# A change to a kernel

A Trainium2 kernel in raw Bass. Each change is traced through the code before it is run; then its result is given, and at the end why.

## The inputs

The reference program's inputs, by name, type and shape:

~~~text
x: float32 [4, 256, 128]
ctx_768: float32 [4, 512, 96]
g_xattn: float32 [2]
g_ffn: float32 [2]
L0_xattn_Wq: float32 [128, 128]
L0_xattn_bq: float32 [128]
L0_xattn_Wk: float32 [96, 128]
L0_xattn_bk: float32 [128]
L0_xattn_Wv: float32 [96, 128]
L0_xattn_bv: float32 [128]
L0_ffn_w_gate: float32 [352, 128]
L0_ffn_w_up: float32 [352, 128]
L0_ffn_w_down: float32 [128, 352]
L1_xattn_Wq: float32 [128, 128]
L1_xattn_bq: float32 [128]
L1_xattn_Wk: float32 [96, 128]
L1_xattn_bk: float32 [128]
L1_xattn_Wv: float32 [96, 128]
L1_xattn_bv: float32 [128]
L1_xattn_W1: float32 [128, 256]
L1_xattn_b1: float32 [256]
L1_xattn_W2: float32 [256, 128]
L1_xattn_b2: float32 [128]
L1_ffn_Wr: float32 [128, 8]
L1_ffn_W1: float32 [8, 128, 512]
L1_ffn_b1: float32 [8, 512]
L1_ffn_W2: float32 [8, 512, 128]
L1_ffn_b2: float32 [8, 128]
~~~

## The kernel

This version passes the check below. Parts that the changes do not touch are left out, as marked.

~~~python
from contextlib import ExitStack
import concourse.bass as bass
from concourse import mybir
ALU = mybir.AluOpType
ACT = mybir.ActivationFunctionType
AX_X = mybir.AxisListType.X
F32 = mybir.dt.float32
BF16 = mybir.dt.bfloat16
I32 = mybir.dt.int32
U32 = mybir.dt.uint32
P = 128
B, LQ, D = 4, 256, 128
LK, DT = 512, 96
NT = LQ // P
NC = LK // P
H, DH = 16, 8
HG, NG = 4, 4
# ... lines 18 to 20 left out
T = B * LQ
TILES = T // P + E - 1
# ... lines 23 to 26 left out
REGION = T
EPS = 1e-5
Q_PARTS = [2, 1, 0, 1, 0, 0]
K_PARTS = [0, 1, 2, 0, 1, 0]
STACK = len(Q_PARTS) * DH
FILL = 112
# ... lines 33 to 41 stand in the diff
        (1.5, "w_norm"), (5.5, "s0"), (10.5, "w_magic"), (7.5, "v0"), (7.5, "pT0"), (11, "w_add"), (11, "pv0"),
        (14, "w_sub"), (13.5, "k1"), (13, "s1"), (14.5, "w_out"), (18, "k1_rest"), (17.5, "v1"), (15.5, "pT1"),
        (17.5, "k1_mid"), (17.5, "pv1"), (18, "w_turn"), (21.5, "k1_last"), (29.5, "k1_store")],
    "B": [
        (19.5, "b_stat"), (22, "b_ln"), (23, "xq_amax"), (23, "xq_inv"), (25, "xq_exp"), (25, "xq_magic"),
        (25, "xq_add"), (25, "xq_sub"), (28, "xqT"), (27.5, "b12"), (30, "gate0"), (32, "up0"), (35, "gate1"),
        (32.5, "hq_amax0"), (32.5, "hq_inv0"), (36, "up1"), (35.5, "hq_exp0"), (35.5, "hq_magic0"),
        (35.5, "hq_add0"), (35.5, "hq_sub0"), (38, "hq_amax1"), (38, "hq_inv1"), (41, "hq_exp1"), (41, "hq_magic1"),
        (41, "hq_add1"), (41.9, "hq_sub1"), (45, "hqT0"), (47, "down0"), (49, "hqT1"), (51, "down1"),
        (52.5, "c_stat"), (54, "c_ln"), (56, "cT"), (57, "q1"), (57, "q1_rest"), (59, "q1_mid"), (61, "q1_last"),
        (62.5, "q1_store")],
    "C": [
# ... lines 54 to 64 left out
        (105.5, "nT3"), (106, "n_move3"), (109.5, "e3_0"), (110.5, "e3_1"), (111.5, "e3_2"), (112.5, "e3_3"),
        (113.5, "e3_4"), (114.5, "e3_5"), (115, "e3_6"), (116.5, "e3_7"), (118, "values3"), (98, "x2b"),
        (87, "live"), (121, "oT0"), (123, "oT1"), (125, "outT"), (128, "w1"), (130, "w2"), (131.5, "d_stat"),
# ... lines 68 to 88 left out
    def after(self, b, name):
        return self.sem, b * len(self.names) + self.at[name]
# ... lines 91 to 103 left out
K_PARTS_MADE, Q_PARTS_MADE = ["k1r", "k1c"], ["q1r", "q1c"]
B_PE = ["xqT", "cT", "q1"]
B_ACT = ["xqT", "c_ln0", "c_ln1", "cT", "q1", "q1a"]
# ... lines 107 to 113 left out
T_DVE = (["orc0", "o0", "orc1", "o1", "x3"] + ln_names("d")
# ... lines 115 to 117 left out
T_POOL = root_names("d") + ["tokens"]
def flamingo_kernel(nc, a):
    out = a["out"]
    with ExitStack() as ctx:
        def sb(name, shape, dt=F32):
            return ctx.enter_context(nc.sbuf_tensor(name, shape, dt))
# ... lines 124 to 129 left out
        row_dram = nc.dram_tensor("row_dram", (E * REGION + P, PAY), F32, kind="Internal").ap()
# ... lines 131 to 133 left out
        onesb = sb("onesb", [P, P], BF16)
# ... lines 135 to 174 left out
        k1p = sb("k1p", [P, 3 * LK], BF16)
# ... lines 176 to 206 left out
        xqT = sb("xqT", [P, LQ])
# ... lines 208 to 217 left out
        ks = sb("ks", [ROWS, NG * HG * LK], BF16)
# ... lines 219 to 237 left out
        ou = sb("ou", [P, NG * LQ])
        orc = sb("orc", [P, NT * H])
        o1 = sb("o1", [P, LQ])
        oT = sb("oT", [P, LQ])
# ... lines 242 to 247 stand in the diff
        lrank = sb("lrank", [P, NT * E])
        lfirst = sb("lfirst", [P, NT])
        onehot = sb("onehot", [P, NT * E], BF16)
        lsub = sb("lsub", [P, NT * E])
        lexp = sb("lexp", [P, NT * E])
        lsum = sb("lsum", [P, NT])
        pmax = sb("pmax", [P, NT])
# ... lines 255 to 271 left out
        exp_i = sb("exp_i", [P, 2 * TILES], I32)
        o = TILES * (PAY + D)
        xg = pT[:, 0:TILES * PAY]
        eo = pT[:, TILES * PAY:o]
        xgT = pT[:, o:o + XT_RING * P]
# ... lines 277 to 284 stand in the diff
        psB = pb("psB", [P, 2 * 512])
        psC = pb("psC", [P, 512])
        psD = pb("psD", [P, 512])
        psG = pb("psG", [P, 512])
        psX = pb("psX", [P, 512])
        ape, aact = Steps(sem("a_pe"), A_PE), Steps(sem("a_act"), A_ACT)
        adve, apool = Steps(sem("a_dve"), A_DVE), Steps(sem("a_pool"), A_POOL)
        bpe, bact = Steps(sem("b_pe"), B_PE), Steps(sem("b_act"), B_ACT)
# ... lines 293 to 297 left out
        apt, aat = by_tile("a_pe_tile", "s", "pT", "pv"), by_tile("a_act_tile", "p", "pT")
# ... lines 299 to 303 left out
        k1_parts, k1_mid = Steps(sem("k1_parts_made"), K_PARTS_MADE), Steps(sem("k1_mid_made"), ["k1b"])
# ... lines 305 to 312 left out
        tdve, tpool = Steps(sem("tail_dve"), T_DVE), Steps(sem("tail_pool"), T_POOL)
# ... lines 314 to 319 left out
        kp_stored, qp_stored = sem("kp_stored"), sem("qp_stored")
# ... lines 321 to 326 left out
        blank_ready, rows_blank, rows_scattered = sem("blank_ready"), sem("rows_blank"), sem("rows_scattered")
# ... lines 328 to 335 left out
        e_xT, e_act, e_out = sem("e_xT"), sem("e_act"), sem("e_out")
        w1_slot_loaded = [sem(f"w1_slot_loaded{u}") for u in range(W1_RING)]
        bias_dve2, b1_ready = sem("tile_bias_dve"), sem("tile_bias_ready")
        def r3(ap, n):
            return ap.rearrange("p (n i) -> p n i", n=n)
# ... lines 341 to 369 left out
        def load_parts(sp, b, dst, dram, g, w):
            n = len(Q_PARTS)
            src = dram[b * n * P:(b + 1) * n * P, :].rearrange("(r h) m -> r h m", h=H)[:, g * HG:(g + 1) * HG, :]
            sp.dma_start(r3(stacked(dst, g, w, FIRST, FILL), HG), src).then_inc(qk_loaded[g], 16)
        def load_rows(sp):
            def row_of(k):
                return sp.value_load(exp_i[0:1, bass.ds(k + TILES, 1)], min_val=0, max_val=E * REGION)
            sp.wait_ge(plan_dve, PLAN)
            for k in range(TILES):
                row = row_of(k)
                if k == 0:
                    sp.wait_ge(rows_scattered, 16 * B * NT)
                sp.dma_start(xg[:, k * PAY:(k + 1) * PAY], row_dram[bass.ds(row, P), :]).then_inc(rows_loaded[k], 16)
        @block.sync
        def _(sp):
            def load(dst, src, loaded):
                if len(src.shape) == 1:
                    src = src.rearrange("(a d) -> a d", a=1) if dst.shape[0] == 1 else src.rearrange("(d a) -> d a", a=1)
                sp.dma_start(dst, src).then_inc(loaded, 16)
# ... lines 389 to 394 left out
            sp.wait_ge(pad_ready, 1)
# ... lines 396 to 411 left out
            sp.wait_ge(*ape.after(0, "ctxT"))
# ... lines 413 to 415 left out
            load(r3(x_in[:, LQ:B * LQ], (B - 1) * NT), a["x"][1:B].rearrange("b (t p) d -> p (b t) d", p=P),
# ... lines 417 to 423 left out
            sp.wait_ge(ones_done, 1)
            sp.wait_ge(stacks_cleared, 3)
            sp.dma_start(r3(ks[FILL:ROWS, :], H),
                         ones_rows[:, :].rearrange("s (o m) -> s o m", o=1).broadcast_to([3, H, LK])
                         ).then_inc(ks_ones, 16)
            sp.dma_start(w2e[:, :].rearrange("p (e c d) -> p (e c) d", e=E, d=D),
                         a["L1_ffn_W2"].rearrange("e (c p) d -> p (e c) d", p=P)).then_inc(ew_loaded, 16)
            def ctxT(b):
                if 0 < b < B - 1:
                    sp.wait_ge(*ape.after(b, "ctxT"))
                    load_ctx(sp, b + 1)
            def k1_store(b):
                sp.wait_ge(*k1_parts.after(b, "k1c"))
                p = r3(k1p[:, :], 3)
                store_parts(sp, b, k_parts, (p, p[:, 0:2, :], p[:, 0:1, :]), LK, kp_stored)
            def q1_store(b):
                sp.wait_ge(*q1_parts.after(b, "q1c"))
                p = r3(q1p[:, :], 3)
# ... lines 442 to 454 stand in the diff
                def f(b):
                    sp.wait_ge(*copied.after(b, f"g{g}"))
                    sp.dma_start(stacked(qs, g, LQ, FILL, ROWS),
                                 nmT[:, g * LQ:(g + 1) * LQ]).then_inc(nm_loaded[g], 16)
                return f
            def experts_in(b):
                if b == 0:
                    sp.wait_ge(bias_dve, 4)
                    for s, part in enumerate((b12a, b12b, b12c)):
                        sp.dma_start(b_rows[s:s + 1, :], part).then_inc(b_rows_loaded, 16)
# ... lines 465 to 469 left out
            load_rows(sp)
            sp.wait_ge(out_scattered, 16 * TILES)
        def mm(o, l, r, start=True, stop=True, **k):
            return nc.tensor.matmul(o, l, r, start=start, stop=stop, **k)
        def mm4(o, l, r, start=True, stop=True):
            for j in range(4):
                last = nc.tensor.matmul(o[32 * j:32 * j + 32, :], l[:, 32 * j:32 * j + 32], r, start=start, stop=stop,
                                        skip_group_check=True)
            return last
        def transposes(o, i, n, w=P):
# ... lines 480 to 485 stand in the diff
                return lambda f: s.__setitem__(name, f)
            @step("ctxT")
            def _(b):
                pe.wait_ge(ctx_loaded, 16 * b + 16)
# ... lines 490 to 497 left out
            def _(b):
# ... lines 499 to 501 left out
                mm4(psX[:, :], wk1[:, :], ctxT[:, :]).then_inc(*kv_pe.step(b, "k1"))
# ... lines 503 to 518 left out
            def _(b):
                pe.wait_ge(*aact.after(b, "a_ln1"))
                transposes(psD, ln_a, NT).then_inc(*ape.step(b, "aT"))
            @step("q0")
            def _(b):
                if b == 0:
                    pe.wait_ge(wqk_act, 4)
                pe.wait_ge(*aact.after(b, "aT"))
                mm(psD[0:DT + 1, 0:LQ], wqk[:, :], lnT[:, :]).then_inc(*ape.step(b, "q0"))
            for t in range(NT):
                @step(f"s{t}")
                def _(b, t=t):
                    if b == 0:
                        pe.wait_ge(v_pad, 1)
                    pe.wait_ge(*aact.after(b, "q0"))
# ... lines 534 to 541 left out
                def _(b, t=t):
# ... lines 543 to 546 left out
                    last.then_inc(*apt[t].step(b, f"pv{t}"))
# ... lines 548 to 560 left out
            def _(b):
                if b:
                    pe.wait_ge(*bact.after(b - 1, "q1a"))
                pe.wait_ge(*rpool.after(b, "xq_out"))
                transposes(psG, xq, NT).then_inc(*bpe.step(b, "xqT"))
            for t in range(NT):
                @step(f"gate{t}")
                def _(b, t=t):
                    if b == 0:
                        pe.wait_ge(set_act, 3)
                    pe.wait_ge(*bact.after(b, "xqT"))
                    if t and b:
                        pe.wait_ge(*bdt[0].after(b, "h0"))
                    mm4(b_bank(b, t)[:, 0:FI], xqT[:, t * P:(t + 1) * P], guT[:, 0:FI]).then_inc(*bpt[t].step(b, f"gate{t}"))
                @step(f"up{t}")
                def _(b, t=t):
                    pe.wait_ge(*bdt[t].after(b, f"u{t}"))
                    mm4(b_bank(b, t)[:, 0:FI], xqT[:, t * P:(t + 1) * P], guT[:, FI:2 * FI]).then_inc(*bpt[t].step(b, f"up{t}"))
# ... lines 579 to 596 left out
            def _(b):
                pe.wait_ge(*bact.after(b, "c_ln1"))
                transposes(psG, ln_c, NT).then_inc(*bpe.step(b, "cT"))
            @step("q1")
            def _(b):
                pe.wait_ge(*bact.after(b, "cT"))
                mm4(psG[:, 0:LQ], wq1[:, :], ln_cT[:, :]).then_inc(*bpe.step(b, "q1"))
            for g in range(NG):
                for i in range(8):
                    @step(f"s{g}_{i}")
                    def _(b, g=g, i=i):
# ... lines 608 to 617 left out
                        mm(psB[:, (n % 2) * 512:(n % 2) * 512 + 512],
                           stacked(qs, g, LQ, 0, FILL)[:, j * LQ + t * P:j * LQ + (t + 1) * P],
                           stacked(ks, g, LK, 0, FILL)[:, j * LK:(j + 1) * LK]).then_inc(*scores.step(b, f"s{g}_{i}"))
# ... lines 621 to 671 left out
            for t in range(NT):
                @step(f"oT{t}")
                def _(b, t=t):
                    if t and b < B - 1:
                        pe.wait_ge(*tdve.after(b, "o0"))
                    elif t:
                        pe.wait_ge(*adt[1].after(b, "x11"))
                    else:
                        pe.wait_ge(*ou_ready.after(b, "g3"))
                        if b:
                            pe.wait_ge(*tdve.after(b - 1, "count"))
                        else:
                            pe.wait_ge(*kv_act.after(B - 1, "v1"))
# ... lines 685 to 689 left out
            def _(b):
                pe.wait_ge(*tdve.after(b, "o1"))
                transposes(psX, o1, NT).then_inc(*tpe.step(b, "outT"))
            @step("w1")
            def _(b):
                if b == 0:
                    pe.wait_ge(w_loaded, 16 * 6)
                pe.wait_ge(*tact.after(b, "outT"))
                for c in range(2):
                    last = mm4(psX[:, c * LQ:(c + 1) * LQ], ff_w1[:, c * D:(c + 1) * D], oT[:, :])
                last.then_inc(*tpe.step(b, "w1"))
            @step("w2")
            def _(b):
# ... lines 703 to 707 left out
                last.then_inc(*tpe.step(b, "w2"))
            @step("dT")
            def _(b):
# ... lines 711 to 713 left out
                last.then_inc(*tpe.step(b, "dT"))
            @step("logit")
            def _(b):
                pe.wait_ge(*tact.after(b, "dT"))
                for t in range(NT):
                    last = mm(psX[:, t * E:(t + 1) * E], dT[:, t * P:(t + 1) * P], wr[:, :])
                last.then_inc(*tpe.step(b, "logit"))
            @step("rank")
            def _(b):
                pe.wait_ge(*tdve.after(b, "lsub"))
# ... lines 724 to 729 left out
                last.then_inc(*tpe.step(b, "rank"))
            return s
        def slot(x, u, w, ring=TILES):
            u = u % ring
            return x[:, u * w:(u + 1) * w]
# ... lines 735 to 740 left out
        def down_bank(k):
            return (psC[:, 0:D], psG[:, 0:D])[k % 2]
        def tile_expert(pe, k):
            return pe.value_load(exp_i[0:1, bass.ds(k, 1)], min_val=0, max_val=E - 1)
        def pe_turn(pe, k):
# ... lines 746 to 748 left out
            nc.tensor.transpose(turn_bank(k), slot(xg, k, PAY)[:, 0:D], ident[:, :]).then_inc(e_turned, 1)
# ... lines 750 to 759 left out
        def pe_down(pe, k, e):
            if k >= 2:
                pe.wait_ge(e_out, k - 1)
            mm(down_bank(k), onesb[0:3, :], b_rows[:, bass.ds(e * (F + D) + F, D)], True, False)
            for c in range(FC):
                pe.wait_ge(e_act, FC * k + c + 1)
                last = mm(down_bank(k), slot(ehT, k, F, H_RING)[:, c * P:(c + 1) * P], w2e[:, bass.ds(e * F + c * D, D)], False,
# ... lines 767 to 769 left out
        def _(pe):
# ... lines 771 to 773 left out
            nc.tensor.transpose(psX[:, 0:P], wq0[:, :], ident[:, :]).then_inc(wqk_pe, 1)
            nc.tensor.transpose(psG[:, 0:DT + 1], wk0[:, :], ident[0:DT + 1, 0:DT + 1]).then_inc(wqk_pe, 1)
            pe.wait_ge(wqk_act, 2)
            mm(psX[:, 0:DT + 1], wqT[:, :], wkT[:, :]).then_inc(wqk_pe, 1)
            mm(psG[0:DT + 1, 0:1], wkT[:, :], bq[:, 0:1]).then_inc(wqk_pe, 1)
            s = pe_steps(pe)
            v1_step = s["v1"]
            def v1(b):
                if b == 0:
                    pe.wait_ge(consts, CONSTS)
                    pe.wait_ge(perm_ready, 3)
                    pe.wait_ge(b12_loaded, 32)
                    for c in range(FC):
                        nc.tensor.transpose(psB[:, 520 + c * E:520 + (c + 1) * E], b12[:, c * P:(c + 1) * P],
                                            ident[0:E, 0:E])
# ... lines 789 to 799 stand in the diff
            for k in range(TILES):
                if k + 2 < TILES:
                    pe_turn(pe, k + 2)
                if k + 1 < TILES:
                    pe_up(pe, k + 1)
# ... lines 805 to 807 left out
        def act_ln(act, b, p, n, src, dst, steps, pool):
            act.wait_ge(*pool.after(b, f"{p}_shift"))
            for t in range(NT):
                o = n * NT + t
                nc.scalar.activation(dst(t), src(t), ACT.Identity, bias=shift[:, o:o + 1],
                                     scale=rstd[:, o:o + 1]).then_inc(*steps.step(b, f"{p}_ln{t}"))
        def act_steps(act):
# ... lines 815 to 820 left out
            def _(b):
                act_ln(act, b, "a", 0, tile(x_in, b * LQ), tile(ln_a), aact, apool)
            @step("b_ln")
            def _(b):
                if b:
                    act.wait_ge(*rpool.after(b - 1, "xq_norm"))
                act_ln(act, b, "b", 1, tile(x1_all, b * LQ), tile(ln_b), ract, rpool)
            @step("c_ln")
            def _(b):
# ... lines 830 to 836 stand in the diff
                act.wait_ge(*ape.after(b, "ctxT"))
                if b:
                    act.wait_ge(*kv_pe.after(b - 1, "v1"))
                nc.scalar.copy(ctxT[0:DT, :], psD[0:DT, :]).then_inc(*aact.step(b, "ctxT"))
            @step("v0")
            def _(b):
# ... lines 843 to 846 left out
                nc.scalar.copy(v0[:, :], psX[:, :]).then_inc(*kv_act.step(b, "v0"))
            @step("k1")
            def _(b):
                act.wait_ge(*kv_pe.after(b, "k1"))
                if b:
                    act.wait_ge(*k1_parts.after(b - 1, "k1r"))
                    act.wait_ge(kp_stored, 48 * b)
                nc.scalar.copy(k1T[:, :], psX[:, :]).then_inc(*kv_act.step(b, "k1"))
                nc.scalar.copy(k1p[:, 0:LK], psX[:, :]).then_inc(*kv_act.step(b, "k1a"))
            @step("k1_mid")
            def _(b):
                act.wait_ge(*k1_parts.after(b, "k1r"))
                nc.scalar.copy(k1p[:, LK:2 * LK], k1r[:, :]).then_inc(*k1_mid.step(b, "k1b"))
# ... lines 860 to 864 left out
            def _(b):
                act.wait_ge(*kv_pe.after(b, "v1"))
                nc.scalar.copy(v_all[:, b * NC * D:(b + 1) * NC * D],
                               psX[:, :]).then_inc(*kv_act.step(b, "v1"))
            @step("aT")
            def _(b):
                act.wait_ge(*ape.after(b, "aT"))
                nc.scalar.copy(lnT[:, :], psD[:, 0:LQ]).then_inc(*aact.step(b, "aT"))
            @step("q0")
            def _(b):
                act.wait_ge(*ape.after(b, "q0"))
                if b == 0:
                    act.wait_ge(wqk_act, 4)
                nc.scalar.activation(q0T[:, :], psD[0:DT + 1, 0:LQ], ACT.Identity, bias=bqs[0:DT + 1, 0:1],
                                     scale=float(D) ** -0.5).then_inc(*aact.step(b, "q0"))
# ... lines 880 to 913 left out
            def _(b):
                act.wait_ge(*bpe.after(b, "xqT"))
                nc.scalar.copy(xqT[:, :], psG[:, 0:LQ]).then_inc(*bact.step(b, "xqT"))
            @step("cT")
            def _(b):
                act.wait_ge(*bpe.after(b, "cT"))
                nc.scalar.copy(ln_cT[:, :], psG[:, 0:LQ]).then_inc(*bact.step(b, "cT"))
            @step("q1")
            def _(b):
                act.wait_ge(*bpe.after(b, "q1"))
                if b == 0:
                    act.wait_ge(bqs_ready, 1)
                if b:
                    act.wait_ge(*q1_parts.after(b - 1, "q1r"))
                    act.wait_ge(qp_stored, 48 * b)
                for dst, name in ((q1T[:, :], "q1"), (q1p[:, 2 * LQ:3 * LQ], "q1a")):
                    nc.scalar.activation(dst, psG[:, 0:LQ], ACT.Identity, bias=bqs[:, 1:2],
                                         scale=float(DH) ** -0.5).then_inc(*bact.step(b, name))
            for g in range(NG):
# ... lines 933 to 943 left out
                        nc.scalar.activation(pT[:, o:o + 512], psA[:, (i % 2) * 512:(i % 2) * 512 + 512],
                                             ACT.Exp).then_inc(*probs.step(b, f"e{g}_{i}"))
                @step(f"values{g}")
                def _(b, g=g):
# ... lines 948 to 955 stand in the diff
                act.wait_ge(*tpe.after(b, "outT"))
                nc.scalar.copy(oT[:, :], psX[:, 0:LQ]).then_inc(*tact.step(b, "outT"))
            @step("w1")
            def _(b):
                act.wait_ge(*tpe.after(b, "w1"))
                for c in range(2):
                    nc.scalar.activation(hT[:, c * LQ:(c + 1) * LQ], psX[:, c * LQ:(c + 1) * LQ], ACT.Relu,
                                         bias=ff_b1[:, c:c + 1]).then_inc(*tact.step(b, f"h{c}"))
            @step("dT")
            def _(b):
                act.wait_ge(*tpe.after(b, "dT"))
                nc.scalar.copy(dT[:, :], psX[:, 0:LQ]).then_inc(*tact.step(b, "dT"))
            @step("route")
            def _(b):
                act.wait_ge(*tdve.after(b, "lsub"))
                nc.scalar.activation(lexp[:, :], lsub[:, :], ACT.Exp).then_inc(*tact.step(b, "lexp"))
            return s
        def w1_load(act, k):
            e = act.value_load(exp_i[0:1, bass.ds(k, 1)], min_val=0, max_val=E - 1)
            act.dma_start(slot(w1s, k, F, W1_RING), a["L1_ffn_W1"][bass.ds(e, 1)].rearrange("o d f -> (o d) f")
                          ).then_inc(w1_slot_loaded[k % W1_RING], 16)
        def act_tile(act, k):
            for c in range(FC):
                if c % 2 == 0:
                    act.wait_ge(e_up, 2 * k + c // 2 + 1)
                nc.scalar.activation(slot(ehT, k, F, H_RING)[:, c * P:(c + 1) * P], up_bank(k, c), ACT.Gelu,
# ... lines 982 to 985 left out
        def _(act):
            def load(dst, src, loaded):
                act.dma_start(dst, src).then_inc(loaded, 16)
            load(r3(x_in[:, 0:LQ], NT), a["x"][0].rearrange("(t p) d -> p t d", p=P), x_loaded)
            load(wq0[:, :], a["L0_xattn_Wq"], wq_loaded)
            act.wait_ge(wqk_pe, 1)
            nc.scalar.copy(wqT[:, :], psX[:, 0:P]).then_inc(wqk_act, 1)
            act.wait_ge(wqk_pe, 2)
            nc.scalar.copy(wkT[:, :], psG[:, 0:DT + 1]).then_inc(wqk_act, 1)
            act.wait_ge(wqk_pe, 3)
            nc.scalar.copy(wqk[:, :], psX[:, 0:DT + 1]).then_inc(wqk_act, 1)
            act.wait_ge(wqk_pe, 4)
            nc.scalar.mul(bqs[0:DT + 1, 0:1], psG[0:DT + 1, 0:1], float(D) ** -0.5).then_inc(wqk_act, 1)
            s = act_steps(act)
            v0_step = s["v0"]
            def v0_and_constants(b):
                if b == 0:
                    act.wait_ge(g_loaded, 32)
                    nc.scalar.activation(tg[:, :], gains[:, :], ACT.Tanh).then_inc(tg_ready, 1)
# ... lines 1005 to 1010 left out
            s["v0"] = v0_and_constants
            def blank_first(n, b_at, name):
                then = s[name]
                def f(b):
# ... lines 1015 to 1022 stand in the diff
            BLOCK = (E * REGION + P) // BLANKS
            for n, (b_at, name) in enumerate(BLANK_AT):
                blank_first(n, b_at, name)
            walk(s)
            nc.scalar.activation(th[:, 0:1], gains[:, 0:1], ACT.Gelu)
# ... lines 1028 to 1033 left out
        def dve_stat(dve, b, steps, p, src, n):
            for t in range(NT):
                o = (n * NT + t) * 6
                nc.vector.bn_stats(stat[:, o:o + 6], src(t)).then_inc(*steps.step(b, f"{p}_stat{t}"))
            for t in range(NT):
                o = (n * NT + t)
                dve.wait_ge(*steps.after(b, f"{p}_stat{t}"))
                nc.vector.bn_aggr(mv[:, 2 * o:2 * o + 2], stat[:, 6 * o:6 * o + 6]).then_inc(*steps.step(b, f"{p}_mv{t}"))
        def quant_shares(dve, s, names, steps, pool, p, src, n, o, before=None):
            ob, nb = o // QB, n // QB
            amax, scale, bump, inv = (x[:, ob:ob + nb] for x in (q_amax, q_scale, q_bump, q_inv))
            norm, exp, add = (x[:, o:o + n] for x in (q_norm, q_exp, q_add))
# ... lines 1046 to 1049 left out
            def inverse(b):
# ... lines 1051 to 1054 left out
                nc.vector.tensor_scalar(bump, scale, 1.0 + 2.0 ** -22, None,
                                        ALU.mult).then_inc(*steps.step(b, f"{p}_bump"))
# ... lines 1057 to 1062 left out
            def magic(b):
                dve.wait_ge(*steps.after(b, f"{p}_exp"))
                nc.vector.tensor_scalar(exp, exp, 1.0, 1.5 * 2.0 ** 22, ALU.max,
                                        ALU.mult).then_inc(*steps.step(b, f"{p}_magic"))
            def plus(b):
                dve.wait_ge(*steps.after(b, f"{p}_magic"))
                nc.vector.tensor_tensor(add, norm, exp, ALU.add).then_inc(*steps.step(b, f"{p}_add"))
            def minus(b):
                dve.wait_ge(*steps.after(b, f"{p}_add"))
                nc.vector.tensor_tensor(add, add, exp, ALU.subtract).then_inc(*steps.step(b, f"{p}_sub"))
            s.update(zip(names, (largest, inverse, exponent, magic, plus, minus)))
        def dve_steps(dve):
# ... lines 1075 to 1086 left out
            for t in range(NT):
# ... lines 1088 to 1093 left out
                def _(b, t=t):
# ... lines 1095 to 1099 left out
                    nc.vector.tensor_tensor(rt0[:, t:t + 1], rs0[:, t:t + 1], tg[:, 0:1],
                                            ALU.mult).then_inc(*adt[t].step(b, f"rt{t}"))
                    dve.wait_ge(*adt[t].after(b, f"rt{t}"))
                    dve.wait_ge(*apt[t].after(b, f"pv{t}"))
                    nc.vector.scalar_tensor_tensor(x1(b, t), a_bank(b, t)[:, 0:D], rt0[:, t:t + 1], x(b, t),
                                                   ALU.mult, ALU.add).then_inc(*adt[t].step(b, f"x1{t}"))
                @step(f"gate{t}")
                def _(b, t=t):
                    dve.wait_ge(*bat[t].after(b, f"th{t}"))
                    nc.vector.scalar_tensor_tensor(b_work(b, t)[1], b_work(b, t)[0], 1.0,
                                                   b_bank(b, t)[:, 0:FI], ALU.add, ALU.mult).then_inc(*bdt[t].step(b, f"u{t}"))
                @step(f"up{t}")
                def _(b, t=t):
                    dve.wait_ge(*bdt[t].after(b, f"u{t}"))
                    dve.wait_ge(*bpt[t].after(b, f"up{t}"))
                    nc.vector.scalar_tensor_tensor(hid[:, t * FI:(t + 1) * FI], b_work(b, t)[1], 0.5,
                                                   b_bank(b, t)[:, 0:FI], ALU.mult, ALU.mult).then_inc(*bdt[t].step(b, f"h{t}"))
                @step(f"down{t}")
                def _(b, t=t):
                    dve.wait_ge(*bpt[t].after(b, f"down{t}"))
                    nc.vector.scalar_tensor_tensor(x2[:, b * LQ + t * P:b * LQ + (t + 1) * P], b_bank(b, t)[:, 0:D], tg[:, 2:3],
                                                   x1(b, t), ALU.mult, ALU.add).then_inc(*bdt[t].step(b, f"x2{t}"))
                @step(f"oT{t}")
                def _(b, t=t):
                    dve.wait_ge(*tpe.after(b, f"oT{t}"))
                    o = o_bank(b, t).rearrange("p (h e) -> p h e", e=32)
                    nc.vector.reciprocal(orc[:, t * H:(t + 1) * H].rearrange("p (h o) -> p h o", o=1),
                                         o[:, :, DH:DH + 1]).then_inc(*tdve.step(b, f"orc{t}"))
                    dve.wait_ge(*tdve.after(b, f"orc{t}"))
                    nc.vector.tensor_tensor(r3(o1[:, t * D:(t + 1) * D], H), o[:, :, 0:DH],
                                            wide(orc[:, t * H:(t + 1) * H], DH), ALU.mult).then_inc(*tdve.step(b, f"o{t}"))
# ... lines 1131 to 1195 left out
            def _(b):
# ... lines 1197 to 1207 left out
                nc.vector.tensor_scalar(ff_b2g[:, :], ff_b2[:, :], tg[:, 1:2], None, ALU.mult).then_inc(set_dve, 1)
# ... lines 1209 to 1225 left out
            pv = r3(pay[:, :], NT)
            lg = r3(psX[:, 0:NT * E], NT)
            def done(i, b, x):
                i.then_inc(*tdve.step(b, x))
                dve.wait_ge(*tdve.after(b, x))
            @step("w2")
            def _(b):
                dve.wait_ge(*tpe.after(b, "w2"))
# ... lines 1234 to 1244 stand in the diff
                nc.vector.tensor_reduce(lmx[:, :], lg, AX_X, ALU.max).then_inc(*tdve.step(b, "lmx"))
            @step("equal")
            def _(b):
                dve.wait_ge(*tdve.after(b, "lmx"))
                nc.vector.tensor_tensor(r3(leq[:, :], NT), lg, wide(lmx[:, :], E),
                                        ALU.is_ge).then_inc(*tdve.step(b, "leq"))
            @step("prefer")
            def _(b):
                if b == 0:
                    dve.wait_ge(consts, CONSTS)
                dve.wait_ge(*tdve.after(b, "leq"))
                nc.vector.tensor_tensor(lrank[:, :], leq[:, :], first_w[:, :],
                                        ALU.mult).then_inc(*tdve.step(b, "lrank"))
            @step("first")
            def _(b):
                dve.wait_ge(*tdve.after(b, "lrank"))
                nc.vector.tensor_reduce(lfirst[:, :], r3(lrank[:, :], NT), AX_X,
                                        ALU.max).then_inc(*tdve.step(b, "lfirst"))
            @step("choose")
            def _(b):
                dve.wait_ge(*tdve.after(b, "lfirst"))
                nc.vector.tensor_tensor(r3(onehot[:, :], NT), r3(lrank[:, :], NT), wide(lfirst[:, :], E),
                                        ALU.is_equal).then_inc(*tdve.step(b, "onehot"))
                nc.vector.tensor_tensor(r3(lsub[:, :], NT), lg, wide(lmx[:, :], E),
                                        ALU.subtract).then_inc(*tdve.step(b, "lsub"))
            @step("route")
            def _(b):
                dve.wait_ge(*tact.after(b, "lexp"))
                nc.vector.tensor_reduce(lsum[:, :], r3(lexp[:, :], NT), AX_X, ALU.add).then_inc(*tdve.step(b, "lsum"))
            @step("gate")
# ... lines 1275 to 1281 stand in the diff
                dve.wait_ge(*tpe.after(b, "rank"))
                done(nc.vector.tensor_tensor(pos[:, :], psX[:, 0:NT * E], count[:, :], ALU.add), b, "pos")
                done(nc.vector.tensor_tensor(pick[:, :], pos[:, :], onehot[:, :], ALU.mult), b, "pick")
                done(nc.vector.tensor_reduce(dest[:, :], r3(pick[:, :], NT), AX_X, ALU.add), b, "dest")
                if b:
                    dve.wait_ge(rows_scattered, 16 * NT * b)
                nc.vector.tensor_copy(desti[:, :], dest[:, :]).then_inc(*tdve.step(b, "desti"))
                nc.vector.tensor_tensor(count[:, :], psX[:, 2 * E:4 * E], count[:, :],
                                        ALU.add).then_inc(*tdve.step(b, "count"))
            return s
        def dve_turned(dve, k):
            dve.wait_ge(e_turned, k + 1)
            nc.vector.tensor_copy(slot(xgT, k, P, XT_RING), turn_bank(k)).then_inc(e_xT, 1)
        def dve_tile(dve, k):
# ... lines 1296 to 1303 stand in the diff
            s = dve_steps(dve)
            def constants(b):
                if b == 0:
                    dve.memset(pay[:, :], 0.0)
                    dve.memset(ones_rows[:, :], 1.0).then_inc(ones_done, 1)
            def b12(b):
                b12_step(b)
                if b == 0:
                    dve.wait_ge(bq1_ready, 1)
                    nc.vector.tensor_scalar(bqs[:, 1:2], psB[:, 512:513], float(DH) ** -0.5, None,
                                            ALU.mult).then_inc(bqs_ready, 1)
# ... lines 1315 to 1326 left out
            dve.wait_ge(*tdve.after(B - 1, "count"))
# ... lines 1328 to 1365 left out
        def pool_rstd(pool, b, p, n, steps, dsteps):
# ... lines 1367 to 1371 left out
            nc.gpsimd.tensor_tensor(ve[:, o:o + NT].rearrange("p (t c) -> p t c", c=1), m[:, :, 1:2],
                                    eps_t[:, :].rearrange("p (t c) -> p t c", c=1),
                                    ALU.add).then_inc(*steps.step(b, f"{p}_ve"))
            pool.wait_ge(*steps.after(b, f"{p}_ve"))
            nc.gpsimd.tensor_tensor(neg_mean[:, o:o + NT].rearrange("p (t c) -> p t c", c=1), m[:, :, 0:1],
                                    neg_one[:, :].rearrange("p (t c) -> p t c", c=1),
                                    ALU.mult).then_inc(*steps.step(b, f"{p}_neg"))
# ... lines 1379 to 1381 left out
            nc.gpsimd.tensor_tensor(shift[:, o:o + NT], neg_mean[:, o:o + NT], rstd[:, o:o + NT],
                                    ALU.mult).then_inc(*steps.step(b, f"{p}_shift"))
# ... lines 1384 to 1391 left out
        def pool_norm(pool, b, steps, dsteps, p, src, n, o=0):
            pool.wait_ge(*dsteps.after(b, f"{p}_inv"))
            nc.gpsimd.tensor_tensor(q_norm[:, o:o + n].rearrange("p (n i) -> p n i", i=QB),
                                    src.rearrange("p (n i) -> p n i", i=QB), wide(q_inv[:, o // QB:(o + n) // QB], QB),
                                    ALU.mult).then_inc(*steps.step(b, f"{p}_norm"))
        def pool_out(pool, b, steps, dsteps, p, dst, n, o=0):
            pool.wait_ge(*dsteps.after(b, f"{p}_sub"))
            nc.gpsimd.tensor_tensor(dst.rearrange("p (n i) -> p n i", i=QB),
                                    q_add[:, o:o + n].rearrange("p (n i) -> p n i", i=QB),
                                    wide(q_scale[:, o // QB:(o + n) // QB], QB),
                                    ALU.mult).then_inc(*steps.step(b, f"{p}_out"))
        def pool_steps(pool):
# ... lines 1404 to 1407 left out
            def _(b):
                pool.wait_ge(*kv_act.after(b, "k1a"))
                nc.gpsimd.tensor_tensor(k1r[:, :], k1T[:, :], k1p[:, 0:LK],
                                        ALU.subtract).then_inc(*k1_parts.step(b, "k1r"))
            @step("k1_last")
            def _(b):
                pool.wait_ge(*k1_mid.after(b, "k1b"))
                nc.gpsimd.tensor_tensor(k1p[:, 2 * LK:3 * LK], k1r[:, :], k1p[:, LK:2 * LK],
                                        ALU.subtract).then_inc(*k1_parts.step(b, "k1c"))
            @step("q1_rest")
            def _(b):
                pool.wait_ge(*bact.after(b, "q1a"))
# ... lines 1420 to 1438 left out
            def _(b):
                if b == 0:
                    nc.gpsimd.memset(ks[:, 0:NG * HG * LK // 2], 0.0).then_inc(stacks_cleared, 1)
            @step("pv0")
            def _(b):
                if b == 0:
                    nc.gpsimd.memset(ks[:, NG * HG * LK // 2:NG * HG * LK], 0.0).then_inc(stacks_cleared, 1)
# ... lines 1446 to 1455 left out
            def _(b):
                if b:
                    pool.wait_ge(*bpe.after(b - 1, "xqT"))
# ... lines 1459 to 1490 left out
            def _(b):
                pool.wait_ge(*bdt[1].after(b, "x21"))
                if b:
                    pool.wait_ge(*tdve.after(b - 1, "x3"))
                else:
                    pool.wait_ge(set_dve, 2)
                nc.gpsimd.tensor_tensor(r3(x2b[:, :], NT), r3(x2[:, b * LQ:(b + 1) * LQ], NT),
                                        ff_b2g[:, :].rearrange("p (o d) -> p o d", o=1).broadcast_to([P, NT, D]),
                                        ALU.add).then_inc(*x2b_ready.step(b, "x2b"))
# ... lines 1500 to 1509 left out
            def _(b):
                pool.wait_ge(*tpool.after(b, "tokens"))
                pool.wait_ge(*tdve.after(b, "desti"))
                for t in range(NT):
                    nc.gpsimd.indirect_dma_start(row_dram[:, :],
                                                 bass.IndirectOffsetOnAxis(desti[:, t:t + 1].bitcast(U32), 0),
                                                 pay[:, t * PAY:(t + 1) * PAY], None).then_inc(rows_scattered, 16)
            return s
        @block.gpsimd
        def _(pool):
            def const(i):
                i.then_inc(consts, 1)
                pool.wait_ge(consts, len(made) + 1)
                made.append(1)
            made = []
            nc.gpsimd.memset(qw_in[:, 5 * D:6 * D], 0.0).then_inc(pad_ready, 1)
            const(nc.gpsimd.memset(ident[:, :], 0.0))
            const(nc.gpsimd.affine_select(out=ident[:, :], in_=ident[:, :], compare_op=ALU.not_equal, fill=1.0, base=0,
                                          pattern=[[-1, P]], channel_multiplier=1))
            const(nc.gpsimd.tensor_copy(identb[:, :], ident[:, :]))
            const(nc.gpsimd.memset(ones[:, :], 1.0))
            const(nc.gpsimd.memset(onesb[:, :], 1.0))
            const(nc.gpsimd.affine_select(out=below[:, :], in_=onesb[:, :], compare_op=ALU.is_gt, fill=0.0, base=0,
                                          pattern=[[1, P]], channel_multiplier=-1))
            const(nc.gpsimd.memset(neg_half[:, :], -0.5))
            const(nc.gpsimd.memset(eps_t[:, :], EPS))
            const(nc.gpsimd.memset(neg_one[:, :], -1.0))
            const(nc.gpsimd.iota(first_w[:, :], [[0, NT], [-1, E]], base=E, channel_multiplier=0,
                                 allow_small_or_imprecise_dtypes=True))
            const(nc.gpsimd.iota(region_base[:, :], [[0, NT], [REGION, E]], base=0, channel_multiplier=0,
                                 allow_small_or_imprecise_dtypes=True))
            const(nc.gpsimd.iota(token_id[:, :], [[P, B * NT]], base=0, channel_multiplier=1))
            const(nc.gpsimd.iota(tile_no[:, :], [[1, TILES], [0, E]], base=0, channel_multiplier=0,
# ... lines 1543 to 1549 stand in the diff
            first_dest = s["dest"]
            def dest(b):
                if b == 0:
                    pool.wait_ge(rows_blank, 16 * BLANKS)
                first_dest(b)
            s["dest"] = dest
            walk(s)
            for k in range(TILES):
                pool.wait_ge(e_out, k + 1)
                token = slot(xg, k, PAY)[:, TOKEN:TOKEN + 1].bitcast(U32)
                nc.gpsimd.indirect_dma_start(out, bass.IndirectOffsetOnAxis(token, 0), slot(eo, k, D), None,
# ... lines 1561 to 1579 left out
~~~

## The check

Each version is built for the chip and then run in the instruction-level simulator with its race detector on. The run must end, and the outputs must be finite and agree with the reference within bounds. A version can fail by a data race, a semaphore race, a deadlock, NaN or inf, wrong values, a read of memory that it has not written, or a refusal by the build. The simulator fills memory that was never written with NaN and refuses most reads of bytes that still belong to an earlier tile.

## Change 1, to the kernel above

~~~diff
--- before.py
+++ after.py
@@ -33,9 +33,10 @@
 ROWS = FILL + 3
 FIRST = FILL - STACK
 PAY = 2 * D + 4
+TOKEN, GATE, X3 = D, D + 1, D + 4
 BLANKS = 13
-BLANK_AT = [(0, "s0"), (0, "pT0"), (0, "s1"), (0, "pT1"), (0, "xqT"), (0, "gate0"), (0, "gate1"), (0, "hqT0"),
-            (0, "hqT1"), (0, "cT"), (1, "aT"), (1, "q0"), (1, "s0")]
+BLANK_AT = [(0, "hqT0"), (0, "cT"), (0, "q1"), (1, "s0"), (1, "gate0"), (1, "hqT0"), (1, "cT"), (1, "q1"), (2, "aT"),
+            (2, "s0"), (2, "gate0"), (2, "gate1"), (2, "hqT0")]
 CHAINS = {
     "A": [
         (-5.5, "ctxT"), (-2.5, "a_stat"), (-1, "a_ln"), (1, "aT"), (0.5, "w_scale"), (3.5, "q0"),
@@ -242,6 +243,7 @@
         hT = sb("hT", [P, 2 * LQ])
         x2b = sb("x2b", [P, LQ])
         pay = sb("pay", [P, NT * PAY])
+        blank = sb("blank", [P, TOKEN + 1])
         dT = sb("dT", [P, LQ])
         lmx = sb("lmx", [P, NT])
         leq = sb("leq", [P, NT * E])
@@ -277,8 +279,6 @@
         ehT = pT[:, o + XT_RING * P:o + XT_RING * P + H_RING * F]
         b1_pick = q_norm[:, 0:TILES * FC * E]
         tg = sb("tg", [P, 4])
-        blank = ou[:, 0:PAY]
-        TOKEN = 2 * D + 1
         PLAN = 14
         CONSTS = 15
         psA = pb("psA", [P, 2 * 512])
@@ -442,13 +442,11 @@
                 store_parts(sp, b, q_parts, (p, p[:, 1:3, :], p[:, 2:3, :]), LQ, qp_stored)
             def load_group(g):
                 def f(b):
-                    if g == 0:
-                        sp.wait_ge(kp_stored, 48 * (b + 1))
+                    sp.wait_ge(kp_stored, 48 * (b + 1))
                     if b:
                         sp.wait_ge(*scoresT.after(b - 1, f"e{g}_7"))
                     load_parts(sp, b, ks, k_parts, g, LK)
-                    if g == 0:
-                        sp.wait_ge(qp_stored, 48 * (b + 1))
+                    sp.wait_ge(qp_stored, 48 * (b + 1))
                     load_parts(sp, b, qs, q_parts, g, LQ)
                 return f
             def n_move(g):
@@ -480,6 +478,10 @@
             for c in range(n):
                 last = nc.tensor.transpose(o[:, c * P:(c + 1) * P], i[:, c * w:(c + 1) * w], ident[:, :])
             return last
+        def keep_busy(n):
+            for _ in range(n):
+                mm(psG[:, :], onesb[:, :], k1p[:, 0:LK])
+        BUSY = {"oT0": 1, "oT1": 2, "outT": 2, "w1": 1, "w2": 3, "dT": 10, "logit": 1, "rank": 4}
         def pe_steps(pe):
             s = {}
             def step(name):
@@ -789,11 +791,27 @@
                     mm(psB[:, 512:513], bq1_row, ones[0:1, 0:1]).then_inc(bq1_ready, 1)
                 v1_step(b)
             s["v1"] = v1
+            def busy_first(name, n):
+                then = s[name]
+                def f(b):
+                    if b == B - 1:
+                        if name == "e3_0":
+                            pe.wait_ge(*bact.after(b, "q1a"))
+                            pe.wait_ge(*k1_parts.after(b, "k1c"))
+                        keep_busy(n)
+                    then(b)
+                s[name] = f
+            for name in [f"e3_{i}" for i in range(8)]:
+                busy_first(name, 1)
+            for name in BUSY:
+                busy_first(name, BUSY[name])
             walk(s)
             pe.wait_ge(ew_loaded, 16)
             pe.wait_ge(b_rows_loaded, 48)
+            keep_busy(22)
             pe.wait_ge(plan_dve, PLAN)
             experts = {0: tile_expert(pe, 0), 1: tile_expert(pe, 1)}
+            keep_busy(18)
             pe_turn(pe, 0)
             pe_up(pe, 0)
             pe_turn(pe, 1)
@@ -830,7 +848,7 @@
                 act_ln(act, b, "c", 2, tile(x2, b * LQ), tile(ln_c), bact, bpool)
             @step("d_ln")
             def _(b):
-                act_ln(act, b, "d", 3, lambda t: pay[:, t * PAY + D:t * PAY + 2 * D],
+                act_ln(act, b, "d", 3, lambda t: pay[:, t * PAY + X3:t * PAY + X3 + D],
                        lambda t: pay[:, t * PAY:t * PAY + D], tact, tpool)
             @step("ctxT")
             def _(b):
@@ -948,8 +966,6 @@
                     act.wait_ge(*values.after(b, f"g{g}"))
                     if g == 0 and b:
                         act.wait_ge(*tpe.after(b - 1, "oT1"))
-                    if g == 0 and b == 0:
-                        act.wait_ge(rows_blank, 16 * BLANKS)
                     nc.scalar.copy(ou[:, g * LQ:(g + 1) * LQ], psC[:, 0:LQ]).then_inc(*ou_ready.step(b, f"g{g}"))
             @step("outT")
             def _(b):
@@ -1015,8 +1031,8 @@
                     if b == b_at:
                         if n == 0:
                             act.wait_ge(blank_ready, 1)
-                        rows = row_dram[n * BLOCK:(n + 1) * BLOCK, :].rearrange("(n p) c -> p n c", p=P)
-                        act.dma_start(rows, blank.rearrange("p (o c) -> p o c", o=1).broadcast_to([P, BLOCK // P, PAY])
+                        rows = row_dram[n * BLOCK:(n + 1) * BLOCK, 0:TOKEN + 1].rearrange("(n p) c -> p n c", p=P)
+                        act.dma_start(rows, blank[:, :].rearrange("p (o c) -> p o c", o=1).broadcast_to([P, BLOCK // P, TOKEN + 1])
                                       ).then_inc(rows_blank, 16)
                     then(b)
                 s[name] = f
@@ -1234,11 +1250,11 @@
                 dve.wait_ge(*x2b_ready.after(b, "x2b"))
                 if b:
                     dve.wait_ge(rows_scattered, 16 * NT * b)
-                done(nc.vector.scalar_tensor_tensor(pv[:, :, D:2 * D], r3(psX[:, 0:LQ], NT), tg[:, 1:2],
+                done(nc.vector.scalar_tensor_tensor(pv[:, :, X3:X3 + D], r3(psX[:, 0:LQ], NT), tg[:, 1:2],
                                                     r3(x2b[:, :], NT), ALU.mult, ALU.add), b, "x3")
             @step("d_stat")
             def _(b):
-                dve_stat(dve, b, tdve, "d", lambda t: pay[:, t * PAY + D:t * PAY + 2 * D], 3)
+                dve_stat(dve, b, tdve, "d", lambda t: pay[:, t * PAY + X3:t * PAY + X3 + D], 3)
             @step("logit")
             def _(b):
                 dve.wait_ge(*tpe.after(b, "logit"))
@@ -1275,7 +1291,7 @@
             def _(b):
                 dve.wait_ge(*tdve.after(b, "lsum"))
                 done(nc.vector.reciprocal(pmax[:, :], lsum[:, :]), b, "pmax")
-                nc.vector.tensor_scalar(pv[:, :, 2 * D:2 * D + 1], pmax[:, :].rearrange("p (t o) -> p t o", o=1),
+                nc.vector.tensor_scalar(pv[:, :, GATE:GATE + 1], pmax[:, :].rearrange("p (t o) -> p t o", o=1),
                                         tg[:, 3:4], None, ALU.mult).then_inc(*tdve.step(b, "gate"))
             @step("rank")
             def _(b):
@@ -1296,8 +1312,8 @@
             if k + 2 < TILES:
                 dve_turned(dve, k + 2)
             dve.wait_ge(e_down, k + 1)
-            nc.vector.scalar_tensor_tensor(slot(eo, k, D), down_bank(k), slot(xg, k, PAY)[:, 2 * D:2 * D + 1],
-                                           slot(xg, k, PAY)[:, D:2 * D], ALU.mult, ALU.add).then_inc(e_out, 1)
+            nc.vector.scalar_tensor_tensor(slot(eo, k, D), down_bank(k), slot(xg, k, PAY)[:, GATE:GATE + 1],
+                                           slot(xg, k, PAY)[:, X3:X3 + D], ALU.mult, ALU.add).then_inc(e_out, 1)
         @block.vector
         def _(dve):
             nc.vector.memset(ctxT[DT:DT + 1, :], 1.0).then_inc(v_pad, 1)
@@ -1543,7 +1559,7 @@
                                  allow_small_or_imprecise_dtypes=True))
             const(nc.gpsimd.iota(exp_no[:, :], [[0, TILES], [1, E]], base=0, channel_multiplier=0,
                                  allow_small_or_imprecise_dtypes=True))
-            const(nc.gpsimd.memset(blank, 0.0))
+            const(nc.gpsimd.memset(blank[:, :], 0.0))
             nc.gpsimd.iota(blank[:, TOKEN:TOKEN + 1].bitcast(I32), [[0, 1]], base=T, channel_multiplier=0
                            ).then_inc(blank_ready, 1)
             s = pool_steps(pool)
~~~

### Trace

1. Hunks in order.
- Constants: TOKEN becomes 128, GATE 129, X3 132. PAY stays 260. BLANK_AT gets 13 new places, in batches 0 to 2.
- `blank` becomes its own SBUF tensor [128, 129], and the alias on `ou` and the local TOKEN go.
- `load_group`: the `kp_stored` and `qp_stored` waits now apply to every g.
- `keep_busy` and BUSY: dummy matmuls into bank psG that read `onesb` and `k1p[:, 0:LK]`. They are placed before e3_0..7 and the tail steps in batch 3, then 22 and 18 more before the expert tiles.
- `d_ln`, `x3`, `d_stat`, the gate and the final combine use the new columns.
- ACT g0 loses `rows_blank`. The blank DMA covers columns 0..128 only.
- Pool's memset of `blank` covers the new tensor.

2. Payload layout. The normalized token fills 0..127, token id 128, gate 129, and x3 132..259, since 132 + 128 = 260 = PAY. Nothing overlaps. Columns 130 and 131 keep the zeros of `dve.memset(pay[:, :], 0.0)`. Writers are `x3` at X3, `d_ln` at 0..127, and the gate at GATE. The token writer is in left-out lines, but T_POOL has a "tokens" step and the scatter reads by the name TOKEN. TOKEN is now a module name, visible inside the function. All printed readers (`d_stat`, `d_ln` source, the combine, the out scatter) have moved with it.

3. Blank blocks. T = 1024 and TILES = 15 gives E = 8, so rows = 8*1024 + 128 = 8320, and BLOCK = 8320/13 = 640 = 5 x 128. Trip n=0 covers rows 0..639, n=6 covers 3840..4479, n=12 covers 7680..8319. Both DMA sides are [128, 5, 129]. Every row gets zeros in 0..127 and T in column 128.

4. The iota increments `blank_ready`, and the memset before it has been waited for by `const`. Removing the g0 wait on `rows_blank` leaves no reader at risk, because `ou` no longer holds the blank rows.

5. Could a scatter meet a blank write? Pool's dest at b=0 still waits `rows_blank, 16 * BLANKS` = 208, which only the completion of all 13 DMAs reaches. The scatter therefore comes after every blank. That wait now depends on ACT reaching (2, "hqT0").

6. Does that wait close a cycle? The blank DMA is issued before `then(b)`, so ACT needs only to finish what precedes hqT0(2). On the Pool side that is mainly xq_out(2), about 27 plus two periods. The batch-0 tail has d_stat at 131.5, with the router after it, so dest(0) falls after that. It is likely that xq_out(2) sits ahead of dest(0). The period and the time of dest are in left-out lines, so this is not shown to be a cycle. DVE's w2(1) waits `rows_scattered` 32, which comes much later.

7. SP waits. For g=1..3 the thresholds 48*(b+1) equal those already passed at g=0 on the same queue. Stores of later batches issued in between only raise the count, and the value has already been reached. No new blocking and no ambiguity follow.

8. `keep_busy` operands: stationary [128,128] bf16, moving [128,512] bf16, output 512 fp32, exactly one bank of 2 KiB, legal by the PSUM limit in the Trainium skill. `onesb` was made among the consts, and `v1(0)` waited CONSTS. `k1p[:, 0:LK]` is written by ACT's k1a. The e3_0 wait on k1c of batch 3 implies k1b, k1r and k1a, and no batch 4 rewrites it. Pool's k1_last reads and writes other columns.

9. psG readers. Printed users in the batch steps are xqT, cT and q1, read by ACT. The last read of batch 3 is q1a, and e3_0 waits for it before the first dummy. Could nT3's copy be in psG? xqT(b+1) waits only q1a(b) and xq_out, and cT only c_ln1, so these psG writes have no wait on such a copy although they interleave with C. That points to a bank other than psG. oT1 of the last batch waits x11, a chain A reader. Its bank is in left-out lines.

10. Later psG use: `down_bank(1)` begins with start=True, so accumulation bits left by the dummies are cleared there. The dummies at 22 and 18 precede pe_turn(0) on PE's queue. Matmuls finish in program order, and the stationary operands here all start at partition 0 (one row tile), so PE against PE is ordered here. The waits add no cycle: q1a and k1c of batch 3 precede the scores that e3_0 needs.

11. Unwritten columns. In a row never scattered to, columns 129..259 of `row_dram` are now written by nobody. `load_rows` still moves all 260 columns, and 15 tiles x 128 = 1920 rows hold only 1024 tokens, so at least 896 loaded rows are padding with NaN in gate and x3. Does it spread? pe_turn transposes `[:, 0:D]` only, which is zeroed, so no NaN enters the transpose. The combine works per partition: eo row = down * gate + x3, NaN in padding rows only.

12. Where do those rows go? The token of a padding row is T = 1024, outside `out`, as before. The scatter's remaining arguments are left out, but the passing design already had to discard those rows. The NaN stays in dropped rows. The exposure is whether the simulator objects to a DMA copying unwritten DRAM, or to NaN in `eo` on the way. The code cannot contain that objection.

13. Space: `blank` adds 516 bytes per partition. The total cannot be formed.

14. Weighing. Banks, blanks, waits and columns hold on the printed lines. The riskiest access is the padded part of `row_dram` read by `load_rows`, whose NaN is confined by the `[:, 0:D]` slice in the transpose and by token T. If the check looks at intermediates, failure would be by NaN at the combine or by the unwritten read. The late blanks against dest(0) come second. The layout seems arranged so that only the columns that matter are blanked. The forecast leans to a pass, with substantial doubt.

Verdict before the run: it passes the check (chance of passing: 62 in 100).

### Result

The version produced NaN or inf.

~~~text
NonfiniteError: row_dram has 15196 nan elements, 45.66105769230769%
~~~

## Trying a fix

Steps 11 and 12 found this. The percentage implies 33280 elements, one 128 x 260 read by `load_rows`; 15196 is 116 x 131, unscattered rows times columns 129..259. The repair must blank all columns; two DMAs per block avoid a full-width `blank` tensor.

~~~diff
--- before.py
+++ after.py
@@ -244,5 +244,5 @@
         x2b = sb("x2b", [P, LQ])
         pay = sb("pay", [P, NT * PAY])
-        blank = sb("blank", [P, TOKEN + 1])
+        blank = sb("blank", [P, X3])
         dT = sb("dT", [P, LQ])
         lmx = sb("lmx", [P, NT])
@@ -1032,7 +1032,9 @@
                         if n == 0:
                             act.wait_ge(blank_ready, 1)
-                        rows = row_dram[n * BLOCK:(n + 1) * BLOCK, 0:TOKEN + 1].rearrange("(n p) c -> p n c", p=P)
-                        act.dma_start(rows, blank[:, :].rearrange("p (o c) -> p o c", o=1).broadcast_to([P, BLOCK // P, TOKEN + 1])
-                                      ).then_inc(rows_blank, 16)
+                        for lo, hi in ((0, X3), (X3, PAY)):
+                            w = hi - lo
+                            rows = row_dram[n * BLOCK:(n + 1) * BLOCK, lo:hi].rearrange("(n p) c -> p n c", p=P)
+                            act.dma_start(rows, blank[:, 0:w].rearrange("p (o c) -> p o c", o=1).broadcast_to([P, BLOCK // P, w])
+                                          ).then_inc(rows_blank, 16)
                     then(b)
                 s[name] = f
@@ -1567,5 +1569,5 @@
             def dest(b):
                 if b == 0:
-                    pool.wait_ge(rows_blank, 16 * BLANKS)
+                    pool.wait_ge(rows_blank, 32 * BLANKS)
                 first_dest(b)
             s["dest"] = dest
~~~

Columns 0..131 receive zeros with the token 1024 at 128, and 132..259 receive zeros from `blank[:, 0:128]`, so every loaded row is finite. The 26 DMAs raise `rows_blank` to 416, which the first scatter now awaits in full. `blank` grows by only 12 bytes per partition. The DMA issue places stay unchanged. The remaining risk is a second fault behind the message, in the expert phase or the dummy matmuls on psG; a pass is likely. Chance of passing: 88 in 100.

The patched version passed the check.

The run confirms that the failure goes once columns 129..259 are blanked too; the patched version was not run on a chip. This cures the fault, since each row that `load_rows` can read is now written in full. It gives up the narrow blanking of the change and issues 26 blank DMAs where there were 13; the separate tensor and the late places stay. The three edits were tested only together.

## Why change 1 failed

The check fails on NaN in bytes that a DMA merely moves, wherever they go afterwards; that rule comes from the check's own text and the message. Before the change the blank DMAs wrote all PAY columns, and `dest` waited for them, so a row that no token reached was still defined.

On a chip (not run) the stale gate and x3 would enter only padding rows: the transpose takes `[:, 0:D]`, the combine works per partition, and the token there is T with or without the patch, unless the scatter's left-out arguments say otherwise.

The trace in hindsight. Step 11 found the fault: columns 129..259 "written by nobody", and `load_rows` moving all 260. Steps 12 and 14 then weighed it wrongly. Step 12 wrote "The code cannot contain that objection" and step 14 still leaned to a pass, on the ground that the NaN was confined to dropped rows. Confinement answers whether `out` is right; the check also fails a read of unwritten memory. That text, `[bass.ds(row, P), :]` and the `0:TOKEN + 1` slice were enough to forecast failure. The 896 padding rows of step 11 made it certain on every schedule.

Step 14 named the late blanks against `dest(0)` as the second risk. The patched version keeps the same `BLANK_AT` places and passed, so they cause no deadlock in the simulator. The order in step 6 was an estimate, not a derivation. The layout, bank and `keep_busy` steps are not contradicted by the passing run.

To carry over. When a change narrows an initialising write of a DRAM buffer, compare its columns with the columns every later DMA loads, not only those that compute uses; under a check that fails NaN on the way, showing that the NaN never reaches the output does not close the suspicion.
